# A change to a kernel

A Trainium2 kernel in raw Bass. Each change is traced through the code before it is run; then its result is given, and at the end why.

## The inputs

From the reference program:

~~~python
kernel_name = 'mk_gnn_resnorm_d1_gnn_r8_fce729'
_drawn_inputs = setup_inputs
def setup_inputs(seed: int=0):
    np.random.seed(seed)
    _w = jnp.asarray
    def _rec_inputs():
        import jax
        import jax.numpy as jnp
        _gk = jax.random.key(seed)
        x = -8.776e-05 + 1 * jax.random.normal(jax.random.fold_in(_gk, 1), (6250, 512), jnp.float32)
        _s = jax.random.randint(jax.random.fold_in(_gk, 2), (50000,), 0, 6250, jnp.int32)
        _d = jax.random.randint(jax.random.fold_in(_gk, 3), (50000,), 0, 6250, jnp.int32)
        _loop = jnp.arange(6250, dtype=jnp.int32)
        src = jnp.concatenate([_s, _d, _loop])
        dst = jnp.concatenate([_d, _s, _loop])
        _o = jnp.argsort(dst, stable=True)
        src = src[_o]
        dst = dst[_o]
        return (x, src, dst)
    x, src, dst = _rec_inputs()
    def _L0_gnn_setup():
        import jax, jax.numpy as jnp
        import numpy as np
        N_NODES = 1250
        N_EDGES = 20000
        D_IN = 512
        D_HID = 512
        D_OUT = 512
        def _gcn_norm(edge_index, n_nodes):
            loop = jnp.arange(n_nodes, dtype=edge_index.dtype)
            src = jnp.concatenate([edge_index[0], loop])
            dst = jnp.concatenate([edge_index[1], loop])
            deg = jax.ops.segment_sum(jnp.ones_like(dst, dtype=jnp.float32), dst, num_segments=n_nodes)
            dinv = jnp.where(deg > 0, jax.lax.rsqrt(jnp.maximum(deg, 1.0)), 0.0)
            norm = dinv[src] * dinv[dst]
            return (src, dst, norm)
        def _gcn_conv(x, W, b, src, dst, norm, n_nodes):
            xw = x @ W
            msg = xw[src] * norm[:, None]
            out = jax.ops.segment_sum(msg, dst, num_segments=n_nodes)
            return out + b
        key = jax.random.key(seed)
        ks = jax.random.split(key, 8)
        x = jax.random.normal(ks[0], (N_NODES, D_IN), dtype=jnp.float32)
        edge_index = jax.random.randint(ks[1], (2, N_EDGES), 0, N_NODES, dtype=jnp.int64)
        def glorot(k, fan_in, fan_out):
            s = jnp.sqrt(6.0 / (fan_in + fan_out))
            return jax.random.uniform(k, (fan_in, fan_out), dtype=jnp.float32, minval=-s, maxval=s)
        W1 = glorot(ks[2], D_IN, D_HID)
        W2 = glorot(ks[3], D_HID, D_OUT)
        W3 = glorot(ks[4], D_OUT, D_OUT)
        b1 = jnp.zeros((D_HID,), jnp.float32)
        b2 = jnp.zeros((D_OUT,), jnp.float32)
        b3 = jnp.zeros((D_OUT,), jnp.float32)
        return {'x': x, 'edge_index': edge_index, 'W1': W1, 'b1': b1, 'W2': W2, 'b2': b2, 'W3': W3, 'b3': b3}
    _L0_gnn_all = _L0_gnn_setup()
    _L0_gnn_in = {k: v for k, v in _L0_gnn_all.items() if k in ('W1', 'b1', 'W2', 'b2', 'W3', 'b3')}
    del _L0_gnn_all
    return {'x': x, 'src': src, 'dst': dst, 'L0_gnn_W1': _L0_gnn_in['W1'], 'L0_gnn_b1': _L0_gnn_in['b1'], 'L0_gnn_W2': _L0_gnn_in['W2'], 'L0_gnn_b2': _L0_gnn_in['b2'], 'L0_gnn_W3': _L0_gnn_in['W3'], 'L0_gnn_b3': _L0_gnn_in['b3']}
def setup_inputs(seed=0):
    import zlib
    import numpy as np
    out = dict(_drawn_inputs(seed))
    spreads = {'L0_gnn_b1': (0.0, 0.1), 'L0_gnn_b2': (0.0, 0.1), 'L0_gnn_b3': (0.0, 0.1)}
    factors = {}
    for name, (base, spread) in spreads.items():
        noise = np.random.default_rng([zlib.crc32(name.encode()), seed]).standard_normal(out[name].shape)
        drawn = base * np.exp(spread * noise) if base else spread * noise
        out[name] = jnp.asarray(drawn.astype(out[name].dtype))
    for name, factor in factors.items():
        out[name] = (out[name] * factor).astype(out[name].dtype)
    return out
~~~

## The kernel

This version passes the check below. Parts that the changes do not touch are left out, as marked.

~~~python
from contextlib import ExitStack
import concourse.bass as bass
from concourse import mybir
F32 = mybir.dt.float32
I32 = mybir.dt.int32
F32R = mybir.dt.float32r
BF16 = mybir.dt.bfloat16
U8 = mybir.dt.uint8
ALU = mybir.AluOpType
ACT = mybir.ActivationFunctionType
AX = mybir.AxisListType
P = 128
EPS = 1e-5
LAYERS = 3
CPQ = 4
QUADS = 4
CPS = CPQ * QUADS
LPG = 8
CPW = 3
CPG = CPW * CPQ
# ... lines 21 to 27 stand in the diff
Y0_SLOTS = 4
A0_SLOTS = 4
WIDE0_SLOTS = 2
BOUNDARY = 3
FIRST_SOURCE = 20
BLOCK = 4
YSLOTS = 8
ASLOTS = 5
WIDE_SLOTS = 5
WINDOW = 5
WIN_EDGES = 128
# ... lines 39 to 51 left out
def gcn_three_layers_resnorm(nc, x, src, dst, W1, b1, W2, b2, W3, b3, out):
# ... lines 53 to 55 left out
    TILES = -(-N // P)
# ... lines 57 to 86 left out
    DENSE_GROUPS, EARLY_GROUPS = dense_groups(DENSE), dense_groups(EARLY_DENSE)
# ... lines 88 to 92 left out
    DENSE_CHUNKS = group_chunk(DENSE_GROUPS) + DENSE
# ... lines 94 to 97 left out
    GROUP = [(layer, own) for layer in range(LAYERS) for own in range(FIRST[layer], GROUPS)]
    QUAD = [(g, a) for g, (layer, own) in enumerate(GROUP) for a in range(CPW) if quad_chunks(own, a)]
    ALL_GROUPS = len(GROUP)
    ALL_QUADS = len(QUAD)
    GROUP_AT = [sum(layer < l for layer, own in GROUP) for l in range(LAYERS + 1)]
    QUAD_AT = [sum(GROUP[g][0] < l for g, a in QUAD) for l in range(LAYERS + 1)]
    QUADS_TO = [sum(h <= g for h, a in QUAD) for g in range(ALL_GROUPS)]
    LAYER_QUADS = [QUAD_AT[l + 1] - QUAD_AT[l] for l in range(LAYERS)]
    DENSE_QUADS = LAYER_QUADS[1]
    BLOCKS = (TILES - 1) // BLOCK + 1
    UNITS = BLOCKS * DENSE
    WPT = -(-P // (HALVES * WINDOW))
    WINDOWS = DENSE * WPT
# ... lines 111 to 116 stand in the diff
    WIDTH = TILES * WINDOW
    HALF = WIDTH // 2
    IOTA = HALF + P
    HOT = WIDTH + WIDTH % 2
    HALF_AT = 256
    TILES_UP = 1 << (TILES - 1).bit_length()
    WIN_AT = 11
    WIN_PACE = 4
# ... lines 125 to 132 left out
    UNITS_TO = [0, DENSE_QUADS - 6, DENSE_QUADS - LAST_WINDOW]
    LAST_TO = DENSE_QUADS - 3
# ... lines 135 to 138 left out
    def block_of(b):
        return [0] if b == 0 else list(range(BLOCK * (b - 1) + 1, BLOCK * b + 1))
    def source(k):
        return (FIRST_SOURCE + k) % TILES
    def unit_quads(layer):
        last = DENSE if layer == LAYERS - 1 else 0
        inner = UNITS - DENSE - last
        return ([-1] * DENSE + [UNITS_FROM + (UNITS_TO[layer] - UNITS_FROM) * k // inner for k in range(inner)]
                + [UNITS_TO[layer] + (LAST_TO - UNITS_TO[layer]) * k // DENSE for k in range(last)])
    UNIT_QUAD = [unit_quads(layer) for layer in range(LAYERS)]
    def load_quads(quads):
        at = [-1] * (BLOCK + 1)
        for b in range(2, BLOCKS):
            free = max(0, quads[(b - 1) * DENSE - 1] + 1)
            at += [free + (quads[b * DENSE] - 3 - free) * k // BLOCK for k in range(BLOCK)]
        return at
    LOAD_QUAD = [load_quads(quads) for quads in UNIT_QUAD]
    SPLIT_QUAD = [[-1, 0, 0, 1, 1] + [q + 2 for q in quads[BLOCK + 1:]] for quads in LOAD_QUAD]
# ... lines 157 to 169 left out
    def units_at(layer, q):
        return [u for u in range(UNITS) if UNIT_QUAD[layer][u] == q]
    def splits_at(layer, q):
        return [k for k in range(TILES) if SPLIT_QUAD[layer][k] == q]
    def first_quad(layer, own):
        return QUAD.index((GROUP.index((layer, own)), 0)) - QUAD_AT[layer]
    def finish_quads(layer):
        if layer > 0:
            sparse = [(first_quad(layer, LAST_GROUP[t] + 1), 0, t) for t in range(DENSE, LOOP_TILES)]
            return sorted(sparse + [(UNIT_QUAD[layer][UNITS - DENSE + t] + 1, 1, t) for t in range(DENSE)])
# ... lines 180 to 194 left out
    def window_bank(w):
        return DENSE_BANKS[w % 2] if w < EARLY_WINDOWS else BUILD_BANK
# ... lines 197 to 199 left out
    def resident(layer, k):
        return k == 0 or source(k) >= DENSE and SPLIT_QUAD[layer][k] < touch_quad(layer, source(k))
# ... lines 202 to 206 left out
    def residual_quads():
        due = {t: at for at, late, t in FINISH[LAYERS - 1]}
        left, found = set(range(TILES)), []
        for j in range(TILES):
            q = RES_FROM + j * (UNITS_TO[LAYERS - 1] - RES_FROM) // TILES
            t = min((t for t in left if residual_split(t) < q), key=lambda t: (t == TILES - 1, due.get(t, DENSE_QUADS), t))
# ... lines 213 to 216 left out
    assert RESIDUAL[-1][1] == TILES - 1 and all(q < at for q, t in RESIDUAL for at, late, u in FINISH[LAYERS - 1] if u == t)
# ... lines 218 to 237 left out
    PAIR_REACH = CPW * P + WIDE
    FAR = SHARE + PAIR_REACH - LINE
    LAST_ROWS = len(quad_chunks(GROUPS - 1, 0)) * WIDE
    assert CPS * N == EDGES and TILES * P - N < P
    assert SPARE * N <= EDGES * P and E == EDGES + N and EDGES % N == 0
    assert D == 512 and LIST_STEPS % 2 == 0 and LAST < P and TAIL_EDGES and CHUNKS <= COLS
    assert (TILES - 1) % X_BATCH == 0 and FULL_BLOCKS + 1 == ROW_BLOCKS == LINE_BLOCKS
# ... lines 245 to 252 stand in the diff
    assert all(q < LAYER_QUADS[layer] for layer in range(LAYERS) for q, late, t in FINISH[layer])
    assert all(abs(a[0] - b[0]) > 1 for a, b in zip(FINISH[0], FINISH[0][1:])) and len(pair_of(0)) == PAIR and Y0_SLOTS == 2 * PAIR
    assert all(len(windows_at(q)) <= WIDE0_SLOTS for q in UNIT0_QUAD) and REST_AT + 2 < UNITS0_FROM and (TILES - 1) % PAIR == 0
    assert all(SPLIT0_QUAD[b] < UNIT0_QUAD[b * EARLY_DENSE] for b in range(PAIRS0))
    assert 0 < EARLY_GROUPS and group_chunk(EARLY_GROUPS + BOUNDARY) >= EARLY_DENSE * (EDGES // N + 1) + BOUNDARY * CPW
    assert FAR > 0 and (P - 2) * SHARE + SHARE + PAIR_REACH <= E and LAST_SHARE < LINE
    lines_dram = nc.dram_tensor("lines_dram", [P * LINE, 1], I32, kind="Internal").ap()
    a_dram = nc.dram_tensor("a_dram", [DENSE * P, TILES * P], U8, kind="Internal").ap()
    y_dram = [nc.dram_tensor(f"y{l}_dram", [TILES * P, D], F32, kind="Internal").ap() for l in range(LAYERS)]
    with ExitStack() as ctx:
# ... lines 263 to 277 left out
        ident = sb("ident", [P, P], F32)
        ones = sb("ones", [P, P], F32)
# ... lines 280 to 294 left out
        deg = sb("deg", [P, 3, TILES], F32)
        ln = sb("ln", [P, 24], F32)
        with ExitStack() as shared:
            def first(name, shape, dt):
                return shared.enter_context(nc.sbuf_tensor(name, shape, dt))
            row_sb = first("row_sb", [P, D], F32)
            y0_words = first("y0_words", [P, 4, D], F32)
            onehot = first("onehot", [P, STORE_QUADS, CPQ, P], F32)
            ring = first("ring", [P, RING, D], F32)
            w2_sb = first("w2_sb", [P, FB, D], F32)
            w123 = first("w123", [P, FB, D], F32)
            bias = first("bias", [P, LAYERS, D], F32)
# ... lines 307 to 319 left out
        assert RING - RING_QUADS * CPQ == 2 * (YSLOTS - 4) and WIDE_SLOTS == FB + 1
# ... lines 321 to 333 left out
        def places(chunks, width):
            return carve(2 * chunks * width // 2).bitcast(BF16).rearrange("p (b c n) -> p b c n", b=2, c=chunks)
# ... lines 336 to 351 left out
        assert cut[0] <= CPS * D
        counts = tmp[0:LOW, COLS:COLS + LIST_GROUPS * MIDS]
        assert LIST_GROUPS * MIDS <= 2 * COLS
# ... lines 355 to 357 left out
        assert 2 * P + 2 * TILES + 3 <= D and LIST_GROUPS <= P
# ... lines 359 to 370 left out
        assert cut[0] <= CPS * D
# ... lines 372 to 376 left out
        assert b_at + 4 * D <= STORE_QUADS * CPQ * P
        near_src = small[:, 0:LINE].bitcast(I32)
        far_dst = small[:, LINE:LINE + FAR].bitcast(I32)
        assert LINE + FAR <= b_at
# ... lines 381 to 385 left out
        assert CHUNKS + GROUPS <= COLS
# ... lines 387 to 393 left out
        assert slots_at <= b_at
        def cutter(rows, words):
            used_words = [0]
            def cut_words(n):
                used_words[0] += n
                assert used_words[0] <= words
                return rows[:, used_words[0] - n:used_words[0]]
            return cut_words
        a_words = BLOCK * P // 4
# ... lines 403 to 416 left out
        assert CHUNKS + PAIR * P // 4 <= COLS
        inv_sum, eps_sum = deg[:, 1, :], deg[:, 2, :]
        assert len(y_rows) == len(y_parts) == YSLOTS and ASLOTS * a_words + y_words <= spare_words
        cut_extra, cut_spare = cutter(extra, extra_words), cutter(spare, spare_words)
        tile_words = TILES * P // 4
        a_words_all = cut_extra(2 * tile_words)
        a_tiles = [a_words_all[:, k * tile_words:(k + 1) * tile_words].bitcast(U8) for k in range(2)]
        v_hot = cut_extra(HOTS * HALVES * HALF_AT // 2).bitcast(BF16).rearrange("p (b h n) -> p b h n", b=HOTS, h=HALVES)
        lo_hot = cut_spare(HOTS * HALVES * P // 2).bitcast(BF16).rearrange("p (b h n) -> p b h n", b=HOTS, h=HALVES)
        v_cols = cut_spare(WIN_PARTS)
        lo_cols = cut_spare(WIN_PARTS)
        v_iota = cut_spare(IOTA // 2).bitcast(BF16)
        cut_tile = cutter(a_words_all, 2 * tile_words)
        win_dst = w2_sb[:, 2:4, :].rearrange("p k n -> p (k n)")[:, 0:WIN_BLOCKS * (WIN_EDGES + 1)].bitcast(I32).rearrange("p (b e) -> p b e", b=WIN_BLOCKS)
        win_src = cut_tile(WIN_BLOCKS * WIN_EDGES).bitcast(I32).rearrange("p (b e) -> p b e", b=WIN_BLOCKS)
        dst_win = win_dst.bitcast(F32)
# ... lines 433 to 441 stand in the diff
        a0_slots += [cut_spare(PAIR * P // 4).bitcast(U8)]
        assert len(a0_slots) == A0_SLOTS and len(y0_low) == Y0_SLOTS and WIDE0_SLOTS * PAIR * P == D
        spare_rows = w1_sb.rearrange("p k n -> p (k n)")
        moving, sign = (spare_rows[:, k * LINE:(k + 1) * LINE].bitcast(I32) for k in range(2))
        owner = spare_rows[:, 0:LINE_BLOCKS * P * PAIRS]
        line_from = kept[:, :, :].rearrange("p k n -> p (k n)").bitcast(F32)
        packed = kept[:, :, :].rearrange("p k n -> p (k n)")[:, 0:LINE]
        ends = bias[:, 0:2, :].rearrange("p l n -> p (l n)")[:, 0:LINE].bitcast(I32)
        assert LINE <= b_at and 2 * LINE <= FB * D and LINE <= 2 * D and LINE_BLOCKS * P * PAIRS <= 2 * COLS
        dst_keep = wT[:, 2:4, :].rearrange("p k n -> p (k n)")[:, 0:LIST_CHUNKS]
        dst_off = w23[:, 3, 0:CPS]
        ps = ctx.enter_context(nc.psum_tensor("ps", [P, 8, 512], F32))
        ORDER_BANK, TURN_BANK, PRODUCT_BANK, DEG_BANK = 4, 4, 5, 7
        LAST_TURN_BANK, LAST_PRODUCT_BANK = 6, 2
        LIST_BANK, OWNER_BANK, HIGH_BANK = 2, 7, 0
        X_BANK, BIAS_BANK, IOTA_BANK = 4, 5, 7
        GROUP_BANK, PLACE_BANK = 4, 2
        SLOT_AT, FIRST_AT = 3 * P, 3 * P
# ... lines 460 to 465 stand in the diff
        iota_spread = sem("iota_spread")
        bias_spread = sem("bias_spread")
        x_spread = sem("x_spread")
        pads_ready = sem("pads_ready")
        line_consts = sem("line_consts")
        near_loaded = sem("near_loaded")
        owner_ready = sem("owner_ready")
        line_found = sem("line_found")
# ... lines 474 to 542 left out
        win_summed = sem("win_summed")
# ... lines 544 to 546 left out
        win_turned = sem("win_turned")
        win_columns = sem("win_columns")
# ... lines 549 to 554 left out
        y_loaded = [sem(f"y_loaded{k}") for k in range(YSLOTS)]
# ... lines 556 to 593 left out
        def closes_layer(n):
            return n + 1 in QUAD_AT
        def chunks_of(n):
            g, a = QUAD[n]
            return quad_chunks(own_of(g), a)
        def loads_of(k, layer, tile):
            return sum((TILES * (m - 1) + j) % YSLOTS == k for m in range(1, layer + 1) for j in LOADED[m] if m < layer or j <= tile)
        def loads0_of(slot, k):
            return sum(j % Y0_SLOTS == slot for j in LOADED0 if j <= k)
        def units_before(layer, b):
            return (layer - 1) * UNITS + b * DENSE
        def slot_users(layer, tile):
            return units_before(layer, BLOCK_OF[tile - YSLOTS] + 1) if tile >= YSLOTS else units_before(layer, 0)
# ... lines 607 to 621 left out
        def _(sp):
# ... lines 623 to 631 left out
            def load_rows(near, edges, width, first):
                for a, rows in NEAR_PARTS:
                    sp.dma_start(near[a:a + rows, 0:width],
                                 bass.AP(edges.tensor, a * SHARE + first, [[SHARE, rows], [1, width]])).then_inc(near_loaded, 16)
            def load_near(near, edges, width):
                load_rows(near, edges, width, 0)
# ... lines 638 to 689 left out
            def load_a0(u):
# ... lines 691 to 696 left out
                width = P * len(pair_of(b))
                sp.dma_start(a0_slots[u % A0_SLOTS][:, 0:width],
                             a_dram[P * t:P * (t + 1), P * source0(PAIR * b):P * source0(PAIR * b) + width]).then_inc(a0_loaded[u % A0_SLOTS], 16)
# ... lines 700 to 711 left out
            def store_a(q):
                for t in range(DENSE):
# ... lines 714 to 716 left out
            def load_a(layer, u):
                b, t = divmod(u, DENSE)
                n = units_before(layer, 0) + u
                first, width = P * source(block_of(b)[0]), P * len(block_of(b))
                if n >= ASLOTS:
                    sp.wait_ge(a_ready, n - ASLOTS + 1)
                sp.dma_start(a_slots[n % ASLOTS][:, 0:width],
                             a_dram[P * t:P * (t + 1), first:first + width]).then_inc(a_loaded[n % ASLOTS], 16)
            def load_y(layer, tile):
# ... lines 726 to 728 left out
                sp.dma_start(y_rows[n % YSLOTS][:, 1, :], node_rows(y_dram[layer], source(tile), 0, P)).then_inc(y_loaded[n % YSLOTS], 16)
# ... lines 730 to 752 left out
            def start_dense(layer):
                if layer == 1:
                    for k in range(2):
                        sp.wait_ge(a_stored[k], 16 * ((DENSE + 1 - k) // 2))
# ... lines 757 to 824 left out
        def _(pool):
# ... lines 826 to 830 left out
            pool.memset(ident[:, :], 0.0).then_inc(consts_ready, 1)
            pool.memset(ones[:, :], 1.0).then_inc(consts_ready, 1)
            pool.wait_ge(consts_ready, 2)
            pool.affine_select(out=ident[:, :], in_=ident[:, :], compare_op=ALU.not_equal, fill=1.0, base=0,
# ... lines 835 to 837 left out
            for row, by, width, base, down in rows:
                pool.iota(row, [[by, width]], base=base, channel_multiplier=down,
# ... lines 840 to 842 left out
            for row, by, width, base, down in rows:
                pool.iota(row, [[by, width]], base=base, channel_multiplier=down,
# ... lines 845 to 858 left out
            def window_consts():
                pool.iota(count_iota, [[1, IOTA]], base=-HALF, channel_multiplier=0,
                          allow_small_or_imprecise_dtypes=True).then_inc(win_consts, 1)
                pool.iota(before_win.rearrange("p (t k) -> p t k", k=PARTS_PER_TILE), [[0, BEFORE_TILES], [WINDOW, PARTS_PER_TILE]], base=0,
                          channel_multiplier=0, allow_small_or_imprecise_dtypes=True).then_inc(win_consts, 1)
            def gather_windows():
                pool.wait_ge(win_found, 1)
                for b in range(WIN_BLOCKS):
                    for rows, edges, width in ((win_dst, dst, WIN_EDGES + 1), (win_src, src, WIN_EDGES)):
                        pool.indirect_dma_start(rows[:, b, 0:width], None, bass.AP(edges.tensor, 0, [[1, E], [1, 1]]),
                                                bass.IndirectOffsetOnAxis(ap=win_idx[:, b:b + 1], axis=0)).then_inc(win_loaded, 16)
            def gather_quad(n):
                layer = layer_of(QUAD[n][0])
                if n in QUAD_AT:
# ... lines 873 to 916 left out
        def _(pe):
            def turn_list(rows, at):
                for b in range(ROW_BLOCKS):
                    mm = pe.transpose(turned[:, at + b * P:at + (b + 1) * P], rows[:, b * P:(b + 1) * P], ident[:, :])
# ... lines 921 to 926 left out
            pe.matmul(ps[:, GROUP_BANK, 0:LIST_GROUPS], ones[0:1, :], firsts, start=True, stop=True)
            pe.matmul(ps[0:LIST_GROUPS, GROUP_BANK, LIST_GROUPS:LIST_GROUPS + 1], firsts, ones[0:1, 0:1],
# ... lines 929 to 942 left out
            def merge_counts():
                pe.wait_ge(counts_copied, 1)
                for m in range(MIDS):
                    mm = pe.transpose(ps[0:LIST_GROUPS, GROUP_BANK, 256 + m * LOW:256 + (m + 1) * LOW],
                                      counts[:, m:LIST_GROUPS * MIDS:MIDS], ident[0:LOW, 0:LOW])
# ... lines 948 to 954 left out
            def count_any(j, buf, first, last):
                pe.wait_ge(any_places, j + 1)
                for k in range(CPS):
                    mm = pe.matmul(ps[:, DEG_BANK, 0:TILES], any_lo_hot[:, buf, k, :], any_hi_hot[:, buf, k, :],
                                   start=(first and k == 0), stop=(last and k == CPS - 1), skip_group_check=True)
# ... lines 960 to 967 left out
            def turn_weight(w, j):
                bank = weight_bank(0)
                for i in range(FB):
                    mm = pe.transpose(bank[:, i * P:(i + 1) * P], w[:, i, j * P:(j + 1) * P], ident[:, :])
# ... lines 972 to 977 left out
            def spread_bias(l):
                bank = weight_bank(0)
                for k in range(FB):
                    mm = pe.matmul(bank[:, k * P:(k + 1) * P], b_row[0:1, l, k * P:(k + 1) * P], ones[0:1, :],
# ... lines 982 to 1008 left out
            pe.matmul(ps[0:1, ORDER_BANK, 0:1], broken[:, 9:10], ones[:, 0:1], start=True, stop=True).then_inc(order_summed, 1)
            def turn_lines():
                pe.wait_ge(lines_ready, 1)
                for b in range(LINE_BLOCKS):
                    pe.transpose(turned[:, LIST_BANK * 512 + b * P:LIST_BANK * 512 + (b + 1) * P], lines_f[:, b * P:(b + 1) * P], ident[:, :])
                for b in range(LINE_BLOCKS):
                    mm = pe.matmul(turned[0:1, HIGH_BANK * 512 + b * P:HIGH_BANK * 512 + (b + 1) * P], hi_f[:, b:b + 1], ident[:, :],
# ... lines 1016 to 1018 left out
                pe.matmul(ps[:, GROUP_BANK, 0:WINDOWS_USED], ones[0:1, :], lo_f[0:1, OFFSET:CHUNKS:CPW],
                          start=True, stop=True).then_inc(low_spread, 1)
                for k in range(CPQ):
                    mm = pe.matmul(ps[k * WIDE:(k + 1) * WIDE, IOTA_BANK, SLOT_AT:SLOT_AT + GROUPS], ones[0:1, 0:WIDE],
# ... lines 1023 to 1026 left out
                pe.matmul(ps[:, GROUP_BANK, FIRST_AT:FIRST_AT + BOUNDARY], ones[0:1, :], first_tiles[0:1, :],
                          start=True, stop=True).then_inc(first_spread, 1)
            def sum_quad(n):
                r, (g, a) = n % RING_QUADS, QUAD[n]
                layer = layer_of(g)
                opens, closes = a == 0, n + 1 == QUADS_TO[g]
                pe.wait_ge(hot_ready, n + 1)
                if opens and g >= BANKS:
                    pe.wait_ge(slots_split, g - BANKS + 1)
                if not closes_layer(n):
                    pe.wait_ge(gathered[r], landed(n))
                for k in range(len(chunks_of(n))):
                    if closes_layer(n):
                        pe.wait_ge(last_gathered[k], 16 * (layer + 1))
                    mm = pe.matmul(ps[k * WIDE:(k + 1) * WIDE, g % BANKS, :], wide_hot[:, r, k, :], ring[:, r * CPQ + k, :],
                                   start=opens, stop=closes, tile_position=(0, k * WIDE), skip_group_check=True)
                mm.then_inc(summed, 1)
            def place_group(g):
                own = own_of(g)
                rows = LAST_ROWS if own == GROUPS - 1 else P
                pe.wait_ge(place_ready, g + 1)
                pe.wait_ge(slots_split, g + 1)
                if g > 0:
                    pe.wait_ge(added, 2 * g)
                pe.matmul(ps[:, PLACE_BANK, :], place_hot[0:rows, g % 2, :], slots_high[0:rows, :], start=True, stop=False)
                pe.matmul(ps[:, PLACE_BANK, :], place_hot[0:rows, g % 2, :], slots_low[0:rows, :],
                          start=False, stop=True).then_inc(placed, 1)
            def turn_done_tile(t):
# ... lines 1055 to 1063 left out
                for k in range(FB):
                    mm = pe.transpose(ps[:, TURN_BANK, k * P:(k + 1) * P], acc[:, D * t + k * P:D * t + (k + 1) * P], ident[:, :])
                mm.then_inc(tile_turned, 1)
            def turn_tile(t):
# ... lines 1068 to 1070 left out
                for k in range(FB):
                    mm = pe.transpose(ps[:, TURN_BANK, k * P:(k + 1) * P], row_sb[:, k * P:(k + 1) * P], ident[:, :])
# ... lines 1073 to 1076 left out
                    pe.wait_ge(h_ready, t)
                for k in range(FB):
                    mm = pe.matmul(ps[:, bank, :], turned_sb[:, k * P:(k + 1) * P], w123[:, k, :],
                                   start=(k == 0), stop=(k == FB - 1))
                mm.then_inc(tile_multiplied, 1)
            def sum_starts():
                pe.wait_ge(win_masks, 1)
                pe.wait_ge(w_copied, W_STEPS)
# ... lines 1085 to 1097 stand in the diff
                if w > EARLY_WINDOWS:
                    pe.wait_ge(win_kept, w)
                elif w > 1:
                    pe.wait_ge(win_kept, w - 1)
                for h in range(HALVES):
                    mm = pe.matmul(ps[:, window_bank(w), HALF_AT * h:HALF_AT * h + WIDTH], lo_hot[:, w % HOTS, h, :],
                                   v_hot[:, w % HOTS, h, 0:WIDTH], start=True, stop=True)
                mm.then_inc(win_built, 1)
# ... lines 1106 to 1112 left out
            def dense0_unit(u):
                b, t = divmod(u, EARLY_DENSE)
                bank = DENSE_BANKS[u % 2]
# ... lines 1116 to 1128 left out
            def dense_unit(layer, u):
                b, t = divmod(u, DENSE)
                n = units_before(layer, 0) + u
                bank = UNIT_BANKS[n % len(UNIT_BANKS)]
                if t == 0:
                    pe.wait_ge(split_ready, TILES * (layer - 1) + block_of(b)[-1] + 1)
                pe.wait_ge(a_ready, n + 1)
                if n >= len(UNIT_BANKS):
                    pe.wait_ge(dense_added, n - len(UNIT_BANKS) + 1)
                tiles = block_of(b)
                for k, tile in enumerate(tiles):
                    for part in range(2):
                        mm = pe.matmul(ps[:, bank, :], wide_slots[n % WIDE_SLOTS][:, P * k:P * (k + 1)],
                                       y_parts[(TILES * (layer - 1) + tile) % YSLOTS][:, part, :],
                                       start=(k == 0 and part == 0), stop=(k == len(tiles) - 1 and part == 1))
                mm.then_inc(dense_done, 1)
# ... lines 1145 to 1157 stand in the diff
                    windows, units = windows_at(q), units0_at(q)
                    sum_quad(q)
                    for w in windows[:1]:
                        build_window(w)
                    if a == 0 and q > 0:
                        place_group(g - 1)
                    if not units:
                        for w in windows[1:2]:
# ... lines 1166 to 1177 left out
            def last_tile(layer):
                place_group(GROUP_AT[layer + 1] - 1)
# ... lines 1180 to 1183 left out
                for k in range(FB):
                    mm = pe.transpose(ps[:, LAST_TURN_BANK, k * P:(k + 1) * P], tile_of(TILES - 1)[:, k * P:(k + 1) * P], ident[:, :])
# ... lines 1186 to 1233 left out
        def _(act):
# ... lines 1235 to 1252 left out
            def root():
                act.wait_ge(deg_ready, 1)
                act.activation(deg[:, 1, :], deg[:, 0, :], ACT.Sqrt).then_inc(sqrt_done, 1)
# ... lines 1256 to 1302 left out
            def keep_windows(windows):
                for w in windows:
# ... lines 1305 to 1308 left out
                    counted = ps[:, window_bank(w), :].rearrange("p (h c) -> p h c", h=HALVES)[:, :, 0:WIDTH].rearrange("p h (s n) -> p h s n", n=WINDOW)
                    a_rows = a_tiles[t % 2].rearrange("p (s n) -> p s n", n=P)
                    node = HALVES * WINDOW * k
                    if k < WPT - 1:
                        act.copy(a_rows[:, :, node:node + HALVES * WINDOW].rearrange("p s (h n) -> p h s n", h=HALVES), counted
                                 ).then_inc(win_kept, 1)
                    else:
                        act.copy(a_rows[:, :, node:node + WINDOW], counted[:, 0, :, :])
                        act.copy(a_rows[:, :, node + WINDOW:P], counted[:, 1, :, 0:LAST_NODES]).then_inc(win_kept, 1)
            def high_part(layer, tile):
                n = TILES * (layer - 1) + tile
                if tile in LOADED[layer]:
                    act.wait_ge(y_loaded[n % YSLOTS], 16 * loads_of(n % YSLOTS, layer, tile))
                if slot_users(layer, tile) > 0:
                    act.wait_ge(dense_done, slot_users(layer, tile))
                act.copy(y_parts[n % YSLOTS][:, 0, :],
                         y_rows[n % YSLOTS][:, 1, :] if tile in LOADED[layer] else tile_of(source(tile))).then_inc(high_ready, 1)
# ... lines 1326 to 1331 left out
            def widen_a0(u):
                width = P * len(pair_of(u // EARLY_DENSE))
# ... lines 1334 to 1336 left out
                act.copy(wide0[:, u % WIDE0_SLOTS, 0:width], a0_slots[u % A0_SLOTS][:, 0:width]).then_inc(a0_ready, 1)
            def widen_a(layer, u):
                n = units_before(layer, 0) + u
                width = P * len(block_of(u // DENSE))
# ... lines 1341 to 1343 left out
                act.copy(wide_slots[n % WIDE_SLOTS][:, 0:width], a_slots[n % ASLOTS][:, 0:width]).then_inc(a_ready, 1)
            def dense_layer(layer):
                if layer == 1:
                    for k in range(2):
                        act.wait_ge(a_stored[k], 16 * ((DENSE + 1 - k) // 2))
                    act.wait_ge(tile_multiplied, TILES)
                high_part(layer, 0)
                for u in units_at(layer, -1):
                    widen_a(layer, u)
                for q in range(DENSE_QUADS):
                    g = QUAD[QUAD_AT[layer] + q][0]
                    for tile in splits_at(layer, q):
                        high_part(layer, tile)
                    for u in units_at(layer, q + 1):
# ... lines 1358 to 1361 left out
                    if QUAD_AT[layer] + q + 1 == QUADS_TO[g]:
# ... lines 1363 to 1370 left out
                if layer == LAYERS - 1:
                    for t in finished_at(layer, DENSE_QUADS - 1)[-1:]:
                        root_turn(TURN_OF[layer][t])
            def first_layer():
                for q in range(LAYER_QUADS[0]):
                    g = QUAD[q][0]
# ... lines 1377 to 1429 left out
        def _(dve):
# ... lines 1431 to 1449 left out
            dve.scalar_tensor_tensor(out=owner, in0=line_from, scalar=share[:, 2:3], in1=owner,
                                     op0=ALU.is_lt, op1=ALU.mult).then_inc(owner_ready, 1)
# ... lines 1452 to 1500 left out
            def check_ends():
                link(dve.tensor_tensor(near_src, near_src, ends, ALU.mult))
# ... lines 1503 to 1515 left out
            def check_rest():
                lead = near_at[:, :]
                mark(dve.scalar_tensor_tensor(out=lead, in0=near_dst[:, 0:SHARE:NEAR], scalar=-float(E // N), in1=lead,
                                              op0=ALU.mult, op1=ALU.add))
# ... lines 1520 to 1525 left out
                mark(dve.tensor_scalar(broken[:, 2:3], broken[:, 2:3], -float(P - 1), None, ALU.add))
                mark(dve.tensor_scalar(broken[:, 6:7], broken[:, 10:11], -float(WIDE - 1), None, ALU.add))
                mark(dve.tensor_scalar(broken[:, 8:9], broken[:, 8:9], -1.0, float(WINDOW), ALU.mult, ALU.add))
                mark(dve.tensor_scalar(broken[:, 7:8], used[:, DENSE_CHUNKS - 1:DENSE_CHUNKS], -float(P * DENSE - 1), None, ALU.add))
                mark(dve.tensor_scalar(broken[:, 12:13], used[:, EARLY_CHUNKS - 1:EARLY_CHUNKS], -float(P * EARLY_DENSE - 1), None, ALU.add))
                mark(dve.tensor_scalar(broken[:, 3:4], broken[:, 3:4], -float(MOST_ENDS), None, ALU.add))
                mark(dve.tensor_scalar(broken[:, 4:5], broken[:, 4:5], -float(MOST_NEAR), None, ALU.add))
                mark(dve.tensor_tensor(broken[:, 5:6], broken[:, 5:6], share[:, 0:1], ALU.mult))
                caught_up()
                mark(dve.tensor_tensor(broken[:, 7:8], broken[:, 7:8], broken[:, 12:13], ALU.max))
                link(dve.tensor_scalar(broken[:, 13:14], broken[:, 13:14], -1.0, float(2 * NEAR - 1 - AHEAD - SPARE), ALU.mult, ALU.add))
# ... lines 1537 to 1566 left out
            link(dve.tensor_scalar(tile_col[:, 2:3], tile_col[:, 1:2], 1.0, None, ALU.add))
# ... lines 1568 to 1596 left out
            def keep_groups():
# ... lines 1598 to 1604 left out
                mark(dve.tensor_scalar(slot_i, ps[:, IOTA_BANK, SLOT_AT:SLOT_AT + GROUPS], own_slot[:, 0:1], None, ALU.add))
                mark(dve.tensor_scalar(mask[:, 0, :], lows, own_place[:, 0:1], 0.5, ALU.is_le, ALU.mult))
# ... lines 1607 to 1612 left out
                dve.tensor_scalar(mask[:, 1, :], lows, own_place[:, 0:1], 0.5, ALU.is_gt, ALU.mult).then_inc(groups_ready, 1)
# ... lines 1614 to 1616 left out
                for part in range(2):
                    dve.scalar_tensor_tensor(out=mask0[:, part, :], in0=ps[:, GROUP_BANK, FIRST_AT:FIRST_AT + BOUNDARY],
                                             scalar=float(EARLY_DENSE - part), in1=mask[:, part, EARLY_GROUPS:EARLY_GROUPS + BOUNDARY],
                                             op0=ALU.is_ge, op1=ALU.mult).then_inc(mask0_ready, 1)
                dve.wait_ge(mask0_ready, 2)
            def invert_degrees(twice):
                d, root, t1 = deg[:, 0, :], deg[:, 1, :], deg[:, 2, :]
                dve.tensor_scalar(d, ps[:, DEG_BANK, 0:TILES], 1.0, None, ALU.add).then_inc(deg_ready, 1)
                dve.wait_ge(sqrt_done, 1)
                link(dve.reciprocal(root, root))
                link(dve.tensor_tensor(t1, root, root, ALU.mult))
                link(dve.tensor_tensor(t1, t1, d, ALU.mult))
                link(dve.tensor_scalar(t1, t1, -0.5, 1.5, ALU.mult, ALU.add))
                link(dve.tensor_tensor(dinv[:, :], root, t1, ALU.mult))
                dve.tensor_scalar(dinv_sum[:, :], dinv[:, :], twice, None, ALU.mult).then_inc(dinv_ready, 1)
                dve.wait_ge(dinv_ready, 1)
            def place_any(j, buf, first):
                if not first:
                    dve.wait_ge(any_counted, j - 1)
                for hot, iota, values, width in ((any_lo_hot, place_iota, lo_f, P), (any_hi_hot, tile_iota, any_tile, TILES)):
                    one = dve.tensor_tensor(hot[:, buf, :, :], iota[:, :].unsqueeze(1).broadcast_to([P, CPS, width]),
                                            values[:, bass.ds(CPS * j, CPS)].unsqueeze(2).broadcast_to([P, CPS, width]),
# ... lines 1639 to 1658 left out
            def add_group(g, units=0, residuals=0):
# ... lines 1660 to 1670 left out
                for part in range(2):
                    rows = tile_of(t + part)
                    near = mask0[:, part, g:g + 1] if g < BOUNDARY else mask[:, part, own:own + 1]
                    dve.scalar_tensor_tensor(out=rows, in0=ps[:, PLACE_BANK, :], scalar=near,
                                             in1=rows, op0=ALU.mult, op1=ALU.add).then_inc(added, 1)
            def bias_rows(layer, t, h=h_sb, bank=PRODUCT_BANK, turn=None):
# ... lines 1677 to 1681 left out
                dve.scalar_tensor_tensor(out=h[:, :], in0=ps[:, bank, :] if layer == 0 else tile_of(t),
                                         scalar=dinv_sum[:, bass.ds(t, 1)], in1=bias[:, 0, :] if layer == 0 else ps[:, BIAS_BANK, :],
                                         op0=ALU.mult, op1=ALU.add).then_inc(h_ready, 1)
            def norm_rows(t):
# ... lines 1686 to 1689 left out
                dve.scalar_tensor_tensor(out=row, in0=tile_of(t), scalar=dinv_sum[:, bass.ds(t, 1)], in1=ps[:, BIAS_BANK, :],
                                         op0=ALU.mult, op1=ALU.add).then_inc(ln_step, 1)
                dve.wait_ge(x_spread, t + 1)
                dve.wait_ge(ln_step, done + 1)
                dve.tensor_tensor(row, row, ps[:, X_BANK, :], ALU.add).then_inc(ln_step, 1)
# ... lines 1695 to 1701 left out
                dve.tensor_scalar(ln[:, 8:9], ln[:, 7:8], EPS, None, ALU.add).then_inc(ln_step, 1)
# ... lines 1703 to 1707 left out
                dve.tensor_scalar(row_sb[:, :], row, ln[:, 6:7], ln[:, 10:11], ALU.subtract, ALU.mult).then_inc(o_ready, 1)
            def scale_sums():
                mark(dve.reciprocal(inv_sum, dinv_sum[:, :]))
                caught_up()
                link(dve.scalar_tensor_tensor(out=eps_sum, in0=inv_sum, scalar=EPS, in1=inv_sum, op0=ALU.mult, op1=ALU.mult))
            def add_residual(j, groups, units):
# ... lines 1714 to 1718 left out
                dve.tensor_tensor(buf, buf, ps[:, BIAS_BANK, :], ALU.add).then_inc(x_biased, 1)
# ... lines 1720 to 1723 left out
                dve.scalar_tensor_tensor(out=tile_of(t), in0=buf, scalar=inv_sum[:, t:t + 1], in1=tile_of(t),
                                         op0=ALU.mult, op1=ALU.add).then_inc(x_added, 1)
# ... lines 1726 to 1728 left out
            def begin_norm(k, t):
# ... lines 1730 to 1736 left out
                dve.tensor_scalar(ln[:, at + 8:at + 9], ln[:, at + 7:at + 8], eps_sum[:, t:t + 1], None, ALU.add).then_inc(norm_step, 1)
            def finish_norm(k, t):
# ... lines 1739 to 1742 left out
                dve.tensor_scalar(tile_of(t), tile_of(t), ln[:, at + 6:at + 7], ln[:, at + 10:at + 11],
                                  ALU.subtract, ALU.mult).then_inc(o_ready, 1)
# ... lines 1745 to 1755 left out
            def window_masks():
                dve.wait_ge(win_consts, 2)
                dve.tensor_copy(v_iota, count_iota)
                dve.tensor_scalar(before_win, before_win, own_place[:, 0:1], None, ALU.is_gt).then_inc(win_masks, 1)
                for b in range(WIN_BLOCKS):
                    mark(dve.tensor_scalar(win_idx[:, b:b + 1], own_place[:, :], float(TILE_FACTOR), float(TILE_FACTOR * P * b), ALU.mult, ALU.add))
                    mark(dve.tensor_scalar(own_node[:, b:b + 1], own_place[:, :], float(WINDOW), float(WINDOW * P * b), ALU.mult, ALU.add))
                caught_up()
                link(dve.tensor_scalar(win_idx, win_idx, TILE_SHIFT, None, ALU.arith_shift_right))
                link(dve.tensor_copy(own_tile, win_idx))
                link(dve.scalar_tensor_tensor(out=own_node, in0=own_tile, scalar=float(P - WINDOW * PARTS_PER_TILE), in1=own_node,
                                              op0=ALU.mult, op1=ALU.add))
            def find_windows():
                dve.wait_ge(win_summed, 1)
                for b in range(WIN_BLOCKS):
# ... lines 1771 to 1777 stand in the diff
                mark(dve.tensor_scalar(win_limit, win_first, -1.0, float(DENSE_EDGES - HALF), ALU.mult, ALU.add))
                dve.tensor_copy(win_idx, win_first).then_inc(win_found, 1)
                caught_up()
            def value_windows():
                wide = [P, WIN_BLOCKS, WIN_EDGES]
                dve.wait_ge(win_loaded, 16 * 2 * WIN_BLOCKS)
                mark(dve.tensor_scalar(v_win.bitcast(I32), win_src, 7, TILES_UP - 1, ALU.arith_shift_right, ALU.bitwise_and))
# ... lines 1785 to 1788 left out
                mark(dve.tensor_tensor(keep_win, dst_win[:, :, 0:WIN_EDGES], dst_win[:, :, 1:WIN_EDGES + 1], ALU.is_equal))
                held = win_src.bitcast(F32)
                link(dve.tensor_tensor(held, count_iota[:, 0:WIN_EDGES].unsqueeze(1).broadcast_to(wide), dst_win[:, :, 0:WIN_EDGES], ALU.subtract))
                for b in range(WIN_BLOCKS):
                    mark(dve.scalar_tensor_tensor(out=keep_win[:, b, :], in0=held[:, b, :], scalar=win_limit[:, b:b + 1],
                                                  in1=keep_win[:, b, :], op0=ALU.is_lt, op1=ALU.mult))
                caught_up()
                for b in range(WIN_BLOCKS):
                    mark(dve.tensor_scalar(held[:, b, :], dst_win[:, b, 0:WIN_EDGES], own_node[:, b:b + 1], 1.0, ALU.subtract, ALU.add))
                caught_up()
                mark(dve.scalar_tensor_tensor(out=keep_win, in0=held, scalar=float(WINDOW + 1), in1=keep_win, op0=ALU.is_lt, op1=ALU.mult))
                link(dve.scalar_tensor_tensor(out=v_win, in0=v_win, scalar=float(WINDOW), in1=held, op0=ALU.mult, op1=ALU.add))
                caught_up()
                dve.tensor_tensor(v_win, v_win, keep_win, ALU.mult).then_inc(win_values, 1)
# ... lines 1803 to 1809 stand in the diff
                    dve.wait_ge(win_built, w - HOTS + 1)
                for h in range(HALVES):
                    at = HALVES * w + h
                    dve.tensor_scalar(lo_hot[:, w % HOTS, h, :], v_iota[:, HALF:HALF + P], lo_cols[:, at:at + 1], None, ALU.is_equal)
                    one = dve.tensor_scalar(v_hot[:, w % HOTS, h, 0:HOT], v_iota[:, 0:HOT], v_cols[:, at:at + 1], None, ALU.is_equal)
                one.then_inc(win_hot, 1)
            def build(q):
                if q == 2:
# ... lines 1818 to 1826 left out
            def low_part(layer, tile):
                n = TILES * (layer - 1) + tile
                dve.wait_ge(high_ready, n + 1)
                dve.tensor_tensor(y_parts[n % YSLOTS][:, 1, :], y_rows[n % YSLOTS][:, 1, :] if tile in LOADED[layer] else tile_of(source(tile)),
                                  y_parts[n % YSLOTS][:, 0, :].bitcast(F32), ALU.subtract).then_inc(split_ready, 1)
# ... lines 1832 to 1836 left out
            def add0_unit(u, groups):
# ... lines 1838 to 1843 left out
                dve.scalar_tensor_tensor(out=rows, in0=ps[:, DENSE_BANKS[u % 2], :], scalar=0.5, in1=rows,
                                         op0=ALU.mult, op1=ALU.add).then_inc(dense0_added, 1)
            def add_unit(layer, u, groups, residuals=0):
# ... lines 1847 to 1853 left out
                rows = tile_of(u % DENSE)
                dve.scalar_tensor_tensor(out=rows, in0=ps[:, UNIT_BANKS[n % len(UNIT_BANKS)], :], scalar=0.5, in1=rows,
                                         op0=ALU.mult, op1=ALU.add).then_inc(dense_added, 1)
            def dense_layer(layer):
# ... lines 1858 to 1861 left out
                for u in units_at(layer, -1):
                    add_unit(layer, u, GROUP_AT[layer])
                    units += 1
                for q in range(DENSE_QUADS):
                    n = QUAD_AT[layer] + q
                    g, a = QUAD[n]
                    residuals = residuals_by(q) if layer == LAYERS - 1 else 0
                    if q > 0:
                        for u in units_at(layer, q - 1):
# ... lines 1871 to 1879 left out
                    for t in done:
                        if t < DENSE:
# ... lines 1882 to 1897 left out
                if layer == LAYERS - 1:
                    for t in finished_at(layer, DENSE_QUADS - 1)[-1:]:
                        finish_norm(TURN_OF[layer][t], t)
            def first_layer():
                for q in range(LAYER_QUADS[0]):
                    g, a = QUAD[q]
# ... lines 1904 to 1929 left out
            def add_any(layer, i, t):
# ... lines 1931 to 1940 left out
                dve.tensor_tensor(tile_of(t), tile_of(t), ps[:, 0, :], ALU.add).then_inc(any_added, 1)
# ... lines 1942 to 2006 left out
~~~

## The check

Each version is built for the chip and then run in the instruction-level simulator with its race detector on. The run must end, and the outputs must be finite and agree with the reference within bounds. A version can fail by a data race, a semaphore race, a deadlock, NaN or inf, wrong values, a read of memory that it has not written, or a refusal by the build. The simulator fills memory that was never written with NaN and refuses most reads of bytes that still belong to an earlier tile. The race detector takes semaphore waits and drains, with what follows from them, as order. Queue order serves between TensorE's matmuls and transposes, except in the row-tile case below; on another engine it does not order a compute instruction's write after an earlier compute instruction's read, whatever the distance. It also counts as data races, when nothing orders them, two engines on one PSUM bank and 32-partition quadrant, reads included; two matmuls from different row tiles of one tiling mode into one bank and quadrant; and two Pool instructions in which different Q7 cores both read or both write the same 16 partitions, the cores being counted from each operand's start partition. A wait on an engine's compute instruction covers its earlier compute instructions. Most reads of SBUF or PSUM bytes last written under another tensor's name are refused, padding included.

## Change 1, to the kernel above

~~~diff
--- before.py
+++ after.py
@@ -21,7 +21,7 @@
 OFFSET = 10
 RING_QUADS = 5
 STORE_QUADS = 7
-DENSE = 19
+DENSE = 20
 DENSE_SPARE = 700
 EARLY_DENSE = 8
 PAIR = 2
@@ -111,6 +111,8 @@
     PARTS_PER_TILE = HALVES * WPT
     WIN_PARTS = HALVES * WINDOWS
     WIN_BLOCKS = -(-WIN_PARTS // P)
+    FULL_WIN_BLOCKS = WIN_BLOCKS - 1
+    REST_PARTS = WIN_PARTS - FULL_WIN_BLOCKS * P
     LAST_NODES = P - WINDOW * (PARTS_PER_TILE - 1)
     TILE_SHIFT = 15
     TILE_FACTOR = (1 << TILE_SHIFT) // PARTS_PER_TILE + 1
@@ -245,8 +247,8 @@
     assert LIST_GROUPS % COUNTS == 0 and COUNTS % 2 == 0 and GPB * MIDS <= 256
     assert N <= 1 << SRC_BITS and P == 1 << 7 and SRC_BITS + 13 + BITS == 32 and 0 < LAST_SHARE < SHARE
     assert LINE * P > EDGES
-    assert (TILES - 1) % BLOCK == 0 and DENSE > 3 * BLOCK - 2 and YSLOTS == 2 * BLOCK and WIN_PARTS <= 512 and WIDTH <= HALF_AT
-    assert HOT <= IOTA <= HALF_AT and 0 < LAST_NODES < WINDOW and 32 * WIN_BLOCKS <= P and DENSE <= 32
+    assert (TILES - 1) % BLOCK == 0 and DENSE > 3 * BLOCK - 2 and YSLOTS == 2 * BLOCK and WIN_PARTS - 512 <= 8 and WIDTH <= HALF_AT
+    assert HOT <= IOTA <= HALF_AT and 0 < LAST_NODES < WINDOW and 32 * WIN_BLOCKS <= HALF_AT and DENSE <= 32
     assert all(r * TILE_FACTOR >> TILE_SHIFT == r // PARTS_PER_TILE for r in range(WIN_PARTS)) and P * WIN_BLOCKS * TILE_FACTOR < 1 << 24
     assert all(sorted(t for q, late, t in finish) == list(range(LOOP_TILES)) for finish in FINISH)
     assert all(LAST_GROUP[t] + 1 < GROUPS for t in range(LOOP_TILES)) and window_quad(WINDOWS - 1) < LAYER_QUADS[0] - 1
@@ -433,9 +435,10 @@
         v_win, lo_win, keep_win = (cut_tile(WIN_BLOCKS * WIN_EDGES).rearrange("p (b e) -> p b e", b=WIN_BLOCKS) for _ in range(3))
         count_iota = row_sb[:, 0:IOTA]
         BEFORE_TILES = -(-P * WIN_BLOCKS // PARTS_PER_TILE)
-        before_win = cut_tile(BEFORE_TILES * PARTS_PER_TILE)
+        before_win = a_words_all[:, 2 * WIN_BLOCKS * WIN_EDGES:2 * WIN_BLOCKS * WIN_EDGES + BEFORE_TILES * PARTS_PER_TILE]
+        assert BEFORE_TILES * PARTS_PER_TILE <= 2 * WIN_BLOCKS * WIN_EDGES
         a0_words = cut_extra(2 * PAIR * P // 4)
-        win_sums = cut_spare(2 * DENSE)
+        win_sums = cut_tile(2 * DENSE)
         own_tile, own_node, win_first, win_limit = (cut_spare(WIN_BLOCKS) for _ in range(4))
         win_idx = cut_spare(WIN_BLOCKS).bitcast(I32)
         a0_slots += [a0_words[:, k * PAIR * P // 4:(k + 1) * PAIR * P // 4].bitcast(U8) for k in range(2)]
@@ -460,6 +463,7 @@
         BUILD_BANK, DENSE_BANKS = 5, (3, 6)
         UNIT_BANKS = (3, 6, 4)
         TURN_BANKS = (BUILD_BANK, 6)
+        REST_BANK = DENSE_BANKS[0]
         iota_ps = ps[:, IOTA_BANK, 2 * P:3 * P]
         turned = ps[:, :, :].rearrange("p b n -> p (b n)")
         consts_ready = sem("consts_ready")
@@ -1085,13 +1089,16 @@
                 for b in range(WIN_BLOCKS):
                     pe.matmul(ps[:, BUILD_BANK, 32 * b:32 * b + DENSE], before_win[:, P * b:P * (b + 1)], deg[:, 0, 0:DENSE],
                               start=True, stop=True)
-                pe.matmul(ps[:, BUILD_BANK, P:P + DENSE], ones[:, :], deg[:, 0, 0:DENSE], start=True, stop=True).then_inc(win_summed, 1)
+                pe.matmul(ps[:, BUILD_BANK, HALF_AT:HALF_AT + DENSE], ones[:, :], deg[:, 0, 0:DENSE], start=True, stop=True).then_inc(win_summed, 1)
             def turn_windows(k):
                 rows = (v_win, lo_win)[k]
                 pe.wait_ge(win_values, 1)
-                for b in range(WIN_BLOCKS):
-                    width = min(P, WIN_PARTS - P * b)
-                    mm = pe.transpose(ps[:, TURN_BANKS[k], P * b:P * b + width], rows[0:width, b, :], ident[0:width, 0:width])
+                for b in range(FULL_WIN_BLOCKS):
+                    pe.transpose(ps[:, TURN_BANKS[k], P * b:P * (b + 1)], rows[:, b, :], ident[:, :])
+                if k > 0:
+                    pe.wait_ge(win_columns, k)
+                mm = pe.transpose(ps[:, REST_BANK, REST_PARTS * k:REST_PARTS * (k + 1)], rows[0:REST_PARTS, FULL_WIN_BLOCKS, :],
+                                  ident[0:REST_PARTS, 0:REST_PARTS])
                 mm.then_inc(win_turned, 1)
             def build_window(w):
                 pe.wait_ge(win_hot, w + 1)
@@ -1145,13 +1152,16 @@
             def dense_layer(layer):
                 for u in units_at(layer, -1):
                     dense_unit(layer, u)
-                for q in range(DENSE_QUADS):
-                    g, a = QUAD[QUAD_AT[layer] + q]
-                    sum_quad(QUAD_AT[layer] + q)
-                    if a == 0 and q > 0:
-                        place_group(g - 1)
-                    for u in units_at(layer, q):
-                        dense_unit(layer, u)
+                for first in range(0, DENSE_QUADS, 2):
+                    pair = range(first, min(first + 2, DENSE_QUADS))
+                    for q in pair:
+                        sum_quad(QUAD_AT[layer] + q)
+                    for q in pair:
+                        g, a = QUAD[QUAD_AT[layer] + q]
+                        if a == 0 and q > 0:
+                            place_group(g - 1)
+                        for u in units_at(layer, q):
+                            dense_unit(layer, u)
             def first_layer():
                 for q in range(LAYER_QUADS[0]):
                     g, a = QUAD[q]
@@ -1771,7 +1781,7 @@
                     mark(dve.scalar_tensor_tensor(out=win_sums[:, 0:DENSE], in0=tile_iota[:, 0:DENSE], scalar=own_tile[:, b:b + 1],
                                                   in1=ps[:, BUILD_BANK, 32 * b:32 * b + DENSE], op0=ALU.is_equal, op1=ALU.mult))
                     mark(dve.scalar_tensor_tensor(out=win_sums[:, DENSE:2 * DENSE], in0=tile_iota[:, 0:DENSE], scalar=own_tile[:, b:b + 1],
-                                                  in1=ps[:, BUILD_BANK, P:P + DENSE], op0=ALU.is_lt, op1=ALU.mult))
+                                                  in1=ps[:, BUILD_BANK, HALF_AT:HALF_AT + DENSE], op0=ALU.is_lt, op1=ALU.mult))
                     caught_up()
                     link(dve.tensor_reduce(win_first[:, b:b + 1], win_sums, AX.X, ALU.add))
                 link(dve.tensor_tensor(win_first, win_first, own_node, ALU.subtract))
@@ -1803,7 +1813,10 @@
             def keep_columns(k):
                 dve.wait_ge(win_turned, k + 1)
                 columns = (v_cols, lo_cols)[k]
-                dve.tensor_scalar(columns, ps[:, TURN_BANKS[k], 0:WIN_PARTS], (-float(HALF + 1), 0.0)[k], None, ALU.add).then_inc(win_columns, 1)
+                plus = (-float(HALF + 1), 0.0)[k]
+                dve.tensor_scalar(columns[:, 0:512], ps[:, TURN_BANKS[k], :], plus, None, ALU.add)
+                dve.tensor_scalar(columns[:, 512:WIN_PARTS], ps[:, REST_BANK, REST_PARTS * k:REST_PARTS * (k + 1)], plus, None,
+                                  ALU.add).then_inc(win_columns, 1)
                 dve.wait_ge(win_columns, k + 1)
             def stage_window(w):
                 if w >= HOTS:
~~~

### Trace

1. Hunks in order.
   - `DENSE` goes 19 to 20.
   - New names `FULL_WIN_BLOCKS` and `REST_PARTS`.
   - Two asserts are loosened.
   - `before_win` becomes a fixed slice of `a_words_all`; `win_sums` moves from `spare` to `a_words_all`.
   - `REST_BANK` is bank 3.
   - `sum_starts` puts its total at column 256 of bank 5.
   - `turn_windows` sends the last block to bank 3 and waits on `win_columns`.
   - PE `dense_layer` issues quads in pairs.
   - `find_windows` reads column 256.
   - `keep_columns` uses two instructions.

2. Shapes. N = 6250 gives TILES = 49 and WIDTH = 245. The loop `for h in range(HALVES)` and the two halves in `keep_windows` give HALVES = 2. WPT is 13, so WINDOWS = 260, PARTS_PER_TILE = 26, WIN_PARTS = 520, WIN_BLOCKS = 5, FULL_WIN_BLOCKS = 4, REST_PARTS = 8 and LAST_NODES = 3.

3. Visible asserts. 520 - 512 = 8 passes `<= 8`. 32 * 5 = 160 <= 256. TILE_FACTOR is 1261; 26 * 1261 = 32786 exceeds 32768 by 18. At tile k the last part needs 18k < 1243, which holds for k = 19. 640 * 1261 = 807040 is below 2^24.

4. Words in `a_words_all`: 2 * 49 * 32 = 3136. `win_src` is 0:640, `v_win` 640:1280, `lo_win` 1280:1920, `keep_win` 1920:2560, `win_sums` 2560:2600. This fits. `before_win` has 25 * 26 = 650 words at 1280:1930, over `lo_win` and ten words of `keep_win`.

5. Is `before_win` dead when `lo_win` is written? PE reads it in `sum_starts`, whose last matmul increments `win_summed`. `find_windows` waits `win_summed >= 1`, and `value_windows` also waits for the gathers, which follow `win_found`. The order is closed by `dve.wait_ge(win_summed, 1)`. Both views are of one tensor, so no name changes. Pool's iota writes it first, then DVE under `win_consts`, then PE under `win_masks`.

6. Does moved `win_sums` meet another access? DVE writes and reads it with `caught_up` and `link` around each trip. Nothing in steps 4 and 5 covers 2560:2600. ACT later fills `a_tiles[1]` (1568:3136), but only after `win_built`, which follows `win_hot` from DVE. Earlier users of the `extra` words are left out.

7. `spare` growth: two column arrays gain 26 words each, five block-sized arrays gain one each, and `win_sums` gives back 38. The net is +19 words. `spare_words` is left out, so the total cannot be formed. `win_dst` needs 5 * 129 = 645 of 1024 words.

8. Starts in bank 5: outputs sit at 0, 32, 64, 96 and 128, the last ending at 148; the total is at 256:276. No columns overlap, and each matmul is its own group, so cleared written-bits cost no data. Both DVE reads name the same columns as the writes. Parts 520 to 639 get tiles 20 to 24: `is_equal` matches nothing and `is_lt` sums all twenty columns, so the gather starts near 43500 of E = 106250. That is in range and finite.

9. Gathers. Ten DMAs give 160, and the wait is `16 * 2 * WIN_BLOCKS` = 160.

10. Transposes, k = 0: four of 128 x 128 fill bank 5 exactly; `rows[0:8, 4, :]` with `ident[0:8, 0:8]` gives [128, 8] in bank 3 at 0:8. For k = 1 bank 6 fills, then bank 3 at 8:16. Could this last write meet DVE's read of bank 3? `pe.wait_ge(win_columns, k)` needs 1, which is incremented by that very read in `keep_columns(0)`. The Trainium skill's PSUM page makes any two engines in one bank and quadrant collide, so this wait is needed and is present. Both small transposes start at partition 0, so they share a row tile.

11. Earlier users of bank 3: list turning reaches it early with DVE readers, ordered by `win_values`. The weight copies, in banks 5 and 6, are ordered by `w_copied, W_STEPS`. Afterwards `build_window(0)` writes bank 3 only after `win_hot` 1, which DVE issues after its column work. Any other ACT reader lies in omitted lines.

12. `keep_columns`: 512 columns from one bank and 8 from bank 3 make 520. The second instruction increments; the wait on it also covers the first. Column `at` reaches 2 * 259 + 1 = 519, inside the array.

13. Does the new PE wait close a cycle? DVE needs `win_turned >= 1` only, and it is incremented before PE waits. A cycle would need DVE to place PE-later work before `keep_columns(0)`. The call sites are left out, so this remains a residual risk.

14. Paired quads. First trip: sum 0, sum 1, units 0, units 1. Middle trip with q opening g: sum q, sum q+1, `place_group(g-1)`, units q, units q+1. If DENSE_QUADS is odd the last trip has one quad, because of `min`. The relative order of places and units is unchanged, so `added`, `dense_added` and `a_ready` counts keep their meaning.

15. Can `sum_quad(q+1)` wait on something held back? If it opens g, it needs `slots_split >= g - BANKS + 1`. With more than one bank, that concerns a group closed before q, whose predecessor was placed in an earlier pair. BANKS itself is omitted. It also needs `hot_ready` q+2 counted within the layer. The hot operand has RING_QUADS = 5 slots, so it can be built ahead, but the building lines are omitted. A cycle exists only if DVE builds quad q+1 after adding group g-1 or units q.

16. ACT at step q widens units of q+1. With five wide slots and about two or three units a quad, it may need units of q, which PE reaches after sum q+1. High parts for step q come before the widening, so DVE's low parts are not held by it. Splits stand at least three quads after the last user of their slot (`free` is unit quad + 1, plus 2), which a one-quad delay does not reach.

17. `a_stored` with DENSE = 20: both parities wait for 10 stores, matching ten even and ten odd tiles.

18. Weighing: the printed lines show no race, stale read or wrong count. The riskiest new access is the second small transpose into bank 3, closed by the `win_columns` wait; next is `before_win` under `lo_win`, closed by `win_summed`. What remains is a slot deadlock from the pairing or from the new wait, or a refusal by a hidden schedule assert or the `spare` size. The forecast is that the version passes.

Verdict before the run: it passes the check (chance of passing: 70 in 100).

### Result

The version passed the check. It also gave the right result on a Trainium2 chip.

## Why change 1 passed

A near version failed with a data race:

~~~text
PsumBankConflict: PSUM bank conflict (core 0): PE WRITE(ps) and the earlier DVE READ(ps) both use PSUM bank 3, partitions 0-31, and nothing orders them: the earlier instruction is DVE instruction #454 and engine PE is only synchronized with DVE instructions through #452.
Prior Instruction I-24666 : DVE TensorScalarPtr out=[dt.float32@onehot_set+2816:[[3584, 128], [1, 8]]] in=[dt.float32@ps_set+1536:[[4096, 128], [1, 8]], -123] op0=AluOpType.add reverse0=False op1=AluOpType.bypass reverse1=False apply_transpose=False is_tensor_scalar_addr=False is_scalar_tensor_tensor=False is_tensor_tensor_scan=False negate_second_output=False  update:S[win_columns]++1
[cut]
~~~

From that version to this one:

~~~diff
--- before.py
+++ after.py
@@ -1096,4 +1096,6 @@
                 for b in range(FULL_WIN_BLOCKS):
                     pe.transpose(ps[:, TURN_BANKS[k], P * b:P * (b + 1)], rows[:, b, :], ident[:, :])
+                if k > 0:
+                    pe.wait_ge(win_columns, k)
                 mm = pe.transpose(ps[:, REST_BANK, REST_PARTS * k:REST_PARTS * (k + 1)], rows[0:REST_PARTS, FULL_WIN_BLOCKS, :],
                                   ident[0:REST_PARTS, 0:REST_PARTS])
~~~

With `DENSE` at 20, `WIN_PARTS` is 520, eight more columns than one bank holds. Both last-block transposes therefore go to `REST_BANK`, bank 3: k = 0 into columns 0:8, k = 1 into 8:16. Between them, `keep_columns(0)` on DVE reads 0:8. The columns are disjoint, but bank and quadrant are the same. The deciding rule is in the check's text and on the PSUM skill page: two engines may not use one bank and quadrant unordered, whatever the columns.

`pe.wait_ge(win_columns, k)` with k = 1 closes it. The DVE read of bank 3 carries the `win_columns` increment, so the second small transpose cannot start before that read ends. There is no circular wait in the printed lines: that read needs only `win_turned` 1, incremented at the end of `turn_windows(0)`.

The near version lacked exactly this wait. Its message names the DVE read at `ps_set+1536` (3 * 512, bank 3), eight columns wide, adding -123, which is `-float(HALF + 1)`, and incrementing `win_columns`. That is the second instruction of `keep_columns(0)`. The message as shown is cut before the PE instruction. The one added wait stands directly before the k = 1 small transpose and the version with it passes, so that transpose is the PE write. No chip result is given for the near version; the PSUM page says such a collision raises an error and can corrupt the read.

The trace in hindsight. The forecast was right, and step 10 decided it: it asked whether the k = 1 write could meet DVE's read in bank 3 and closed that with the wait whose absence failed the near version. Recounted: 520 parts, 5 blocks, 8 left over, 650 words at 1280:1930, +19 words of `spare`, 160 for the gathers. Steps 6, 7, 11, 13, 15 and 16 rested partly on left-out lines (earlier users of the `extra` words, `spare_words`, other bank 3 readers, DVE call sites, `BANKS`, the hot-operand builder), and step 16 also on a guessed unit count per quad. The pass settles the race doubts of steps 6 and 11 and the space, hidden-assert and deadlock doubts of steps 7, 13, 15, 16 and 18; the right result on the chip agrees.

To carry over. When overflow columns of two successive outputs are packed into one spare PSUM bank, check that the second TensorE write waits for the other engine's read of the first, because disjoint columns do not separate them. Check also that the awaited increment sits on the read of that bank, or on a later compute instruction of the reading engine, or follows a wait or drain that covers the read, and does not itself depend on the waiting write.
